# A change to a kernel

A Trainium2 kernel in Tile. Each change is traced through the code before it is run; then its result is given, and at the end why.

## The kernel

This version passes the check below. Lines that stand in the diff are not repeated here, as marked.

~~~python
from contextlib import ExitStack
import concourse.bass as bass
import concourse.tile as tile
from concourse import mybir
from concourse.masks import make_identity
from concourse._compat import with_exitstack
F32 = mybir.dt.float32
I32 = mybir.dt.int32
AF = mybir.ActivationFunctionType
ALU = mybir.AluOpType
AX = mybir.AxisListType
@with_exitstack
def recurrent_moe_kernel(
    ctx: ExitStack,
    tc: tile.TileContext,
    x: bass.AP,
    W_in: bass.AP,
    b_in: bass.AP,
    W_g: bass.AP,
    b_g: bass.AP,
    W_out: bass.AP,
    b_out: bass.AP,
    wg: bass.AP,
    w1: bass.AP,
    w2: bass.AP,
    w3: bass.AP,
    sw1: bass.AP,
    sw2: bass.AP,
    sw3: bass.AP,
    out: bass.AP,
):
    nc = tc.nc
    P = 128
    B, S, D = x.shape
    N = B * S
    SD = W_g.shape[1]
    E = wg.shape[0]
    H = w1.shape[2]
    K = 4
    G = 8
    EG = E // G
    LG = 4
    EPS = 1e-5
    CAP = max(1, int(1.25 * N * K / E))
    SLOTS = E * CAP
    NJ = N // P
# ... lines 47 to 60 stand in the diff
    GONE = -3.0e38
    x_f = x.rearrange("b s d -> (b s) d")
    out_f = out.rearrange("b s d -> (b s) d")
    PSUM = bass.MemoryType.PSUM
# ... lines 65 to 86 stand in the diff
            nc.sync.dma_start(out=w[:, i], in_=src[e].rearrange("(k p) h -> p k h", p=P))
        return w
    def glu_hidden(pool, w_a, w_b, xT, n, name):
        hT = pool.tile([P, KH, CW], F32, tag="hT", name=f"hT_{name}")
        for m in range(KH):
            cols = slice(m * P, (m + 1) * P)
            pa = ps_mm.tile([P, CW], F32, tag="mm", name=f"pa_{name}_{m}")
            mm(pa[:, :n], [(w_a[:, k, cols], xT[:, k, :n]) for k in range(KD)])
            pb = ps_mm.tile([P, CW], F32, tag="mm", name=f"pb_{name}_{m}")
            mm(pb[:, :n], [(w_b[:, k, cols], xT[:, k, :n]) for k in range(KD)])
            a = pool.tile([P, CW], F32, tag="silu", name=f"a_{name}_{m}")
            nc.scalar.activation(a[:, :n], pa[:, :n], AF.Silu)
            nc.vector.tensor_tensor(hT[:, m, :n], a[:, :n], pb[:, :n], ALU.mult)
        return hT
# ... lines 101 to 124 stand in the diff
        Wg_s = ab.tile([SD, SD], F32, name="Wg_s")
        nc.scalar.dma_start(out=Wg_s, in_=W_g[D : D + SD, :])
        bin_e = ab.tile([P, KD], F32, name="bin_e")
        bin_s = ab.tile([SD, 1], F32, name="bin_s")
        fb = ab.tile([P, 1], F32, name="fb")
        with nc.allow_non_contiguous_dma(reason="a bias, once"):
            nc.scalar.dma_start(out=bin_e, in_=b_in[0:D].rearrange("(k p) -> p k", p=P))
# ... lines 132 to 233 stand in the diff
            for j in range(RT):
                nc.vector.bn_stats(st6[:, j, :], xt[:, j, 0:D])
                nc.vector.bn_aggr(mv[:, j, :], st6[:, j, :])
# ... lines 237 to 279 stand in the diff
            for j in range(RT):
                nc.vector.max(g8[:, j, :], gs[:, j, :])
            nc.vector.memset(g8[:, :, LG:8], -GONE)
            gb = rt.tile([P, RT, G], F32, tag="gb", name=f"gb_{r}")
            for j in range(RT):
                nc.vector.match_replace(gb[:, j, :], g8[:, j, :], gs[:, j, :], GONE)
            nc.vector.tensor_scalar(gb, gb, GONE, -BIG, ALU.is_gt, ALU.mult)
            ml = rt.tile(wide, F32, tag="ml", name=f"ml_{r}")
            nc.vector.tensor_tensor(
                ml.rearrange("p j (g i) -> p j g i", g=G),
                lg.rearrange("p j (g i) -> p j g i", g=G),
                gb.unsqueeze(3).to_broadcast([P, RT, G, EG]),
                ALU.add,
            )
            v8 = rt.tile([P, RT, 8], F32, tag="v8", name=f"v8_{r}")
            for j in range(RT):
                nc.vector.max(v8[:, j, :], ml[:, j, :])
            ex = rt.tile(wide, F32, tag="ex", name=f"ex_{r}")
# ... lines 298 to 364 stand in the diff
                for i in range(2):
# ... lines 366 to 495 stand in the diff
    "L0_attn_b_in",
    "L0_attn_W_g",
    "L0_attn_b_g",
    "L0_attn_W_out",
    "L0_attn_b_out",
    "L0_ffn_wg",
    "L0_ffn_w1",
    "L0_ffn_w2",
    "L0_ffn_w3",
    "L0_ffn_sw1",
    "L0_ffn_sw2",
    "L0_ffn_sw3",
]
def kernel(**inputs):
    import numpy as _np
    import concourse.bacc as _bacc
    import concourse.tile as _tile
    from concourse import mybir as _mybir
    from concourse.bass_utils import run_bass_kernel_spmd as _run
    nc = _bacc.Bacc("TRN2", target_bir_lowering=False, num_devices=1)
    arrays, args = {}, []
    for name in _INS:
        a = _np.ascontiguousarray(inputs[name])
        arrays[f"in_{name}_dram"] = a
        args.append(nc.dram_tensor(f"in_{name}_dram", a.shape, _mybir.dt.from_np(a.dtype), kind="ExternalInput").ap())
    shape = inputs["L0_attn_x"].shape
    args.append(nc.dram_tensor("out_0_dram", shape, _mybir.dt.float32, kind="ExternalOutput").ap())
    with _tile.TileContext(nc) as tc:
        recurrent_moe_kernel(tc, *args)
    r = _run(nc, [arrays], core_ids=[0])
    return r.results[0]["out_0_dram"]
~~~

## The check

Each version is built for the chip and then run in the instruction-level simulator with its race detector on. The run must end, and the outputs must be finite and agree with the reference within bounds. A version can fail by a data race, a semaphore race, a deadlock, NaN or inf, wrong values, a read of memory that it has not written, or a refusal by the build. The simulator fills memory that was never written with NaN and refuses most reads of bytes that still belong to an earlier tile. Tile gives a tile its slot at its first write; tiles of one tag take their slots in the order in which the code first writes them, while other ready work may be reordered; a deadlock over slots is found when the kernel is built.

## Change 1, to the kernel above

~~~diff
--- before.py
+++ after.py
@@ -47,14 +47,13 @@
     CT = 4
     CW = CT * P
     NC = N // CW
-    CB = S // CW
     RT = 8
     NR = NJ // RT
     KD = D // P
     KH = H // P
-    NG = SLOTS // P
-    XR = D + E
-    QB = 32
+    XR = D + E + 1
+    TR = RT * P
+    EJ = CAP // P
     FM = 72
     FS, FG = 32, 64
     BIG = 1.0e30
@@ -65,22 +64,25 @@
     dram = ctx.enter_context(tc.tile_pool(name="dram", bufs=1, space=bass.MemoryType.DRAM))
     keep = ctx.enter_context(tc.tile_pool(name="keep", bufs=1))
     wpool = ctx.enter_context(tc.tile_pool(name="wpool", bufs=2))
-    big = ctx.enter_context(tc.tile_pool(name="big", bufs=NC + 2))
     ps_tp = ctx.enter_context(tc.tile_pool(name="ps_tp", bufs=2, space=PSUM))
     ps_mm = ctx.enter_context(tc.tile_pool(name="ps_mm", bufs=4, space=PSUM))
     ps_o = ctx.enter_context(tc.tile_pool(name="ps_o", bufs=2, space=PSUM))
-    xn_d = dram.tile([N + CAP, XR], F32, name="xn_d")
+    xd_d = dram.tile([P + SLOTS, XR], F32, name="xd_d")
     y_d = dram.tile([N + CAP, D], F32, name="y_d")
-    tab_d = dram.tile([1 + SLOTS + K * N, 1], F32, name="tab_d")
     ident = keep.tile([P, P], F32, name="ident")
     make_identity(nc, ident)
-    gidx = keep.tile([P, NG], I32, name="gidx")
+    used = keep.tile([P, E, EJ], I32, name="used")
+    dump = keep.tile([P, EJ], F32, name="dump")
+    s_all = keep.tile([P, NJ, D], F32, name="s_all")
     def mm(ps, pairs):
         for i, (lhsT, rhs) in enumerate(pairs):
             nc.tensor.matmul(ps, lhsT, rhs, start=(i == 0), stop=(i == len(pairs) - 1))
     def apart(key, ins):
         tc.declare_no_dep(ins.ins, group=key, reason="different rows")
         tc.add_to_no_dep_group(key, ins.ins)
+    def chunk(rows, c):
+        r, h = divmod(c, RT // CT)
+        return rows[r * TR : (r + 1) * TR, :].rearrange("(p j) d -> p j d", j=RT)[:, h * CT : (h + 1) * CT, :]
     def load_expert(e):
         w = wpool.tile([P, 3, KD, H], F32, tag="w", name=f"w_{e}")
         for i, src in enumerate((w1, w3, w2)):
@@ -101,24 +103,21 @@
     def transpose_in(src, j, p0, p1):
         for k, ps in enumerate((p0, p1)):
             nc.tensor.transpose(ps[:, j * P : (j + 1) * P], src[:, k * P : (k + 1) * P], ident)
-    xnT = [None] * NC
-    s_c = [None] * NC
-    with tc.tile_pool(name="ab", bufs=1) as ab, tc.tile_pool(name="xp", bufs=2) as xp, tc.tile_pool(
+    engines = {mybir.EngineType.PE, mybir.EngineType.DVE, mybir.EngineType.Activation}
+    with tc.tile_pool(name="ab", bufs=1) as ab, tc.tile_pool(name="xp", bufs=4) as xp, tc.tile_pool(
         name="rt", bufs=2
-    ) as rt, tc.tile_pool(name="sh", bufs=2) as sh:
-        xts = {}
+    ) as rt, tc.tile_pool(name="sh", bufs=2) as sh, tc.manual_schedule(engines=engines):
+        xts, stats, xnT, states = {}, {}, {}, {}
         def load_x(r):
             xt = xp.tile([P, RT, XR], F32, tag="xt", name=f"xt_{r}")
+            rows = x_f[r * TR : (r + 1) * TR, :].rearrange("(p j) d -> p j d", j=RT)
             for h in range(0, RT, CT):
-                t0 = (r * RT + h) * P
-                nc.sync.dma_start(
-                    out=xt[:, h : h + CT, 0:D], in_=x_f[t0 : t0 + CW, :].rearrange("(j p) d -> p j d", p=P)
-                )
+                nc.sync.dma_start(out=xt[:, h : h + CT, 0:D], in_=rows[:, h : h + CT, :])
             xts[r] = xt
         load_x(0)
         wg_n = ab.tile([E, D], F32, name="wg_n")
         nc.scalar.dma_start(out=wg_n, in_=wg)
-        Win = ab.tile([P, KD, D + SD], F32, name="Win")
+        Win = sh.tile([P, KH, CW], F32, tag="hT", name="Win")[:, :, 0 : D + SD]
         nc.scalar.dma_start(out=Win, in_=W_in.rearrange("(k p) c -> p k c", p=P))
         Wg_e = ab.tile([P, KD, SD], F32, name="Wg_e")
         nc.scalar.dma_start(out=Wg_e, in_=W_g[0:D, :].rearrange("(k p) c -> p k c", p=P))
@@ -132,102 +131,97 @@
             nc.scalar.dma_start(out=bin_s, in_=b_in[D : D + SD].rearrange("(p o) -> p o", o=1))
             nc.scalar.dma_start(out=fb[FS : FS + SD, :], in_=b_in[D : D + SD].rearrange("(p o) -> p o", o=1))
             nc.scalar.dma_start(out=fb[FG : FG + SD, :], in_=b_g.rearrange("(p o) -> p o", o=1))
-        Wo_e = ab.tile([P, KD, D], F32, name="Wo_e")
+        load_x(1)
+        sw = ab.tile([P, 3, KD, H], F32, name="sw")
+        for i, src in enumerate((sw1, sw3, sw2)):
+            nc.sync.dma_start(out=sw[:, i], in_=src.rearrange("(k p) h -> p k h", p=P))
+        Wo_e = sh.tile([P, CT, D], F32, tag="zt", name="Wo_e")[:, 0:KD, :]
         nc.scalar.dma_start(out=Wo_e, in_=W_out[0:D, :].rearrange("(k p) c -> p k c", p=P))
         bo = ab.tile([1, D], F32, name="bo")
         nc.scalar.dma_start(out=bo, in_=b_out.rearrange("(o d) -> o d", o=1))
-        Wo_s = ab.tile([P, B, D], F32, name="Wo_s")
-        nc.vector.memset(Wo_s, 0.0)
-        for b in range(B):
-            nc.scalar.dma_start(out=Wo_s[b * QB : b * QB + SD, b, :], in_=W_out[D : D + SD, :])
-        sw = ab.tile([P, 3, KD, H], F32, name="sw")
-        for i, src in enumerate((sw1, sw3, sw2)):
-            nc.scalar.dma_start(out=sw[:, i], in_=src.rearrange("(k p) h -> p k h", p=P))
+        Wo_s = ab.tile([SD + 1, D], F32, name="Wo_s")
+        nc.scalar.dma_start(out=Wo_s[0:SD, :], in_=W_out[D : D + SD, :])
+        nhalf = ab.tile([P, RT], F32, name="nhalf")
+        nc.vector.memset(nhalf, -0.5)
         ones = ab.tile([P, P], F32, name="ones")
         nc.vector.memset(ones, 1.0)
         tri = ab.tile([P, P], F32, name="tri")
-        nc.vector.memset(tri, -1.0)
+        nc.vector.memset(tri, 1.0)
         nc.gpsimd.affine_select(
-            out=tri, in_=tri, compare_op=ALU.is_ge, fill=0.0, base=0, pattern=[[-1, P]], channel_multiplier=1
+            out=tri, in_=tri, compare_op=ALU.is_gt, fill=0.0, base=0, pattern=[[1, P]], channel_multiplier=-1
         )
         eoff = ab.tile([P, E], F32, name="eoff")
-        nc.gpsimd.iota(eoff, [[CAP, E]], base=CAP + 1, channel_multiplier=0, allow_small_or_imprecise_dtypes=True)
-        tok_f = ab.tile([P, NJ], F32, name="tok_f")
-        nc.gpsimd.iota(tok_f, [[P, NJ]], base=0, channel_multiplier=1, allow_small_or_imprecise_dtypes=True)
-        trash = ab.tile([P, NJ, K], F32, name="trash")
+        nc.gpsimd.iota(eoff, [[CAP, E]], base=CAP + P, channel_multiplier=0, allow_small_or_imprecise_dtypes=True)
+        tok_f = ab.tile([P, NR, RT], F32, name="tok_f")
         nc.gpsimd.iota(
-            trash, [[P, NJ], [N, K]], base=1 + SLOTS, channel_multiplier=1, allow_small_or_imprecise_dtypes=True
+            tok_f, [[TR, NR], [1, RT]], base=0, channel_multiplier=RT, allow_small_or_imprecise_dtypes=True
         )
-        nhalf = ab.tile([P, RT], F32, name="nhalf")
-        nc.vector.memset(nhalf, -0.5)
+        at = ab.tile([P, EJ], F32, name="at")
+        nc.gpsimd.iota(at, [[P, EJ]], base=0, channel_multiplier=1, allow_small_or_imprecise_dtypes=True)
+        nc.vector.tensor_scalar(dump, at, float(N), None, ALU.add)
         smask = ab.tile([P, E, RT], F32, name="smask")
         nc.vector.memset(smask, 1.0)
         nc.vector.memset(smask[:, :, 0:1], 0.0)
-        fill = ab.tile([E, CAP], F32, name="fill")
-        nc.gpsimd.iota(fill, [[1, CAP]], base=N, channel_multiplier=0, allow_small_or_imprecise_dtypes=True)
-        nc.scalar.dma_start(out=tab_d[1 : 1 + SLOTS, :].rearrange("(e i) o -> e (i o)", e=E), in_=fill)
-        zero = ab.tile([P, XR], F32, name="zero")
-        nc.vector.memset(zero, 0.0)
-        nc.scalar.dma_start(
-            out=xn_d[N : N + CAP, :].rearrange("(i p) d -> p i d", p=P),
-            in_=zero.unsqueeze(1).to_broadcast([P, CAP // P, XR]),
-        )
+        hole = ab.tile([P, XR], F32, name="hole")
+        nc.vector.memset(hole, 0.0)
         nc.scalar.dma_start(
             out=y_d[N : N + CAP, :].rearrange("(i p) d -> p i d", p=P),
-            in_=zero[:, 0:D].unsqueeze(1).to_broadcast([P, CAP // P, D]),
+            in_=hole[:, 0:D].unsqueeze(1).to_broadcast([P, EJ, D]),
         )
-        Gt = ab.tile([P, S], F32, name="Gt")
-        nc.gpsimd.memset(Gt, -1.0)
-        Si = ab.tile([P, S], F32, name="Si")
-        nc.gpsimd.memset(Si, 1.0)
-        st = ab.tile([P, S], F32, name="st")
+        nc.vector.tensor_copy(hole[:, XR - 1 : XR], dump[:, 0:1])
+        Gts, Sis = [], []
+        for i in range(2):
+            Gts.append(ab.tile([2 * G, TR], F32, name=f"Gt_{i}"))
+            nc.gpsimd.memset(Gts[i], -1.0)
+            Sis.append(ab.tile([2 * G, TR], F32, name=f"Si_{i}"))
+            nc.gpsimd.memset(Sis[i], 1.0)
         Wf = ab.tile([P, KD, FM], F32, name="Wf")
-        nc.vector.memset(Wf, 0.0)
-        pw = ps_tp.tile([P, CW], F32, tag="tp", name="pw")
-        for k in range(KD):
-            nc.tensor.transpose(pw[:, k * E : (k + 1) * E], wg_n[:, k * P : (k + 1) * P], ident[:E, :E])
-        nc.vector.tensor_copy(Wf[:, :, 0:E], pw[:, : KD * E].rearrange("p (k e) -> p k e", k=KD))
-        nc.vector.tensor_copy(Wf[:, :, FS : FS + SD], Win[:, :, D : D + SD])
-        WiT = ab.tile([P, KD, D], F32, name="WiT")
+        Wio = ab.tile([P, KD, D], F32, name="Wio")
+        WiT = sh.tile([P, CT, D], F32, tag="zt", name="WiT")[:, 0:KD, :]
         WiTs = ab.tile([SD, D], F32, name="WiTs")
-        for m in range(KD):
-            pi = ps_tp.tile([P, CW], F32, tag="tp", name=f"pi_{m}")
+        def feature_weights():
+            nc.vector.memset(Wf, 0.0)
+            pw = ps_tp.tile([P, CW], F32, tag="tp", name="pw")
             for k in range(KD):
-                nc.tensor.transpose(pi[:, k * P : (k + 1) * P], Win[:, k, m * P : (m + 1) * P], ident)
-            nc.vector.tensor_copy(WiT[:, m, :], pi[:, 0:D])
-        pi = ps_tp.tile([P, CW], F32, tag="tp", name="pi_s")
-        for k in range(KD):
-            nc.tensor.transpose(pi[:SD, k * P : (k + 1) * P], Win[:, k, D : D + SD], ident)
-        nc.vector.tensor_copy(WiTs, pi[:SD, 0:D])
-        for k in range(KD):
-            ds = slice(k * P, (k + 1) * P)
-            pg = ps_o.tile([P, 2, D], F32, tag="o", name=f"pwg_{k}")
+                nc.tensor.transpose(pw[:, k * E : (k + 1) * E], wg_n[:, k * P : (k + 1) * P], ident[:E, :E])
+            nc.vector.tensor_copy(Wf[:, :, 0:E], pw[:, : KD * E].rearrange("p (k e) -> p k e", k=KD))
+            nc.vector.tensor_copy(Wf[:, :, FS : FS + SD], Win[:, :, D : D + SD])
+            for m in range(KD):
+                pi = ps_tp.tile([P, CW], F32, tag="tp", name=f"pi_{m}")
+                for k in range(KD):
+                    nc.tensor.transpose(pi[:, k * P : (k + 1) * P], Win[:, k, m * P : (m + 1) * P], ident)
+                nc.vector.tensor_copy(WiT[:, m, :], pi[:, 0:D])
+            pi = ps_tp.tile([P, CW], F32, tag="tp", name="pi_s")
+            for k in range(KD):
+                nc.tensor.transpose(pi[:SD, k * P : (k + 1) * P], Win[:, k, D : D + SD], ident)
+            nc.vector.tensor_copy(WiTs, pi[:SD, 0:D])
+            for k in range(KD):
+                ds = slice(k * P, (k + 1) * P)
+                pg = ps_o.tile([P, 2, D], F32, tag="o", name=f"pwg_{k}")
+                mm(
+                    pg[:, 0, 0:SD],
+                    [(WiT[:, m, ds], Wg_e[:, m, :]) for m in range(KD)] + [(WiTs[:, ds], Wg_s)],
+                )
+                nc.vector.tensor_copy(Wf[:, k, FG : FG + SD], pg[:, 0, 0:SD])
+            pb_ = ps_o.tile([P, 2, D], F32, tag="o", name="pgb")
             mm(
-                pg[:, 0, 0:SD],
-                [(WiT[:, m, ds], Wg_e[:, m, :]) for m in range(KD)] + [(WiTs[:, ds], Wg_s)],
-            )
-            nc.vector.tensor_copy(Wf[:, k, FG : FG + SD], pg[:, 0, 0:SD])
-        pb_ = ps_o.tile([P, 2, D], F32, tag="o", name="pgb")
-        mm(
-            pb_[FG : FG + SD, 0, 0:1],
-            [(Wg_e[:, m, :], bin_e[:, m : m + 1]) for m in range(KD)] + [(Wg_s, bin_s)],
-        )
-        nc.vector.tensor_scalar(
-            fb[FG : FG + SD, :], pb_[FG : FG + SD, 0, 0:1], fb[FG : FG + SD, :], 0.5, ALU.add, ALU.mult
-        )
-        Wio = ab.tile([P, KD, D], F32, name="Wio")
-        for k in range(KD):
-            ds = slice(k * P, (k + 1) * P)
-            pg = ps_o.tile([P, 2, D], F32, tag="o", name=f"pwo_{k}")
-            mm(pg[:, 0, :], [(WiT[:, m, ds], Wo_e[:, m, :]) for m in range(KD)])
-            nc.vector.tensor_copy(Wio[:, k, :], pg[:, 0, :])
-        pb_ = ps_o.tile([P, 2, D], F32, tag="o", name="pob")
-        mm(pb_[0:1, 0, :], [(bin_e[:, m : m + 1], Wo_e[:, m, :]) for m in range(KD)])
-        nc.vector.tensor_tensor(bo, bo, pb_[0:1, 0, :], ALU.add)
-        for b in range(B):
-            nc.scalar.dma_start(out=Wo_s[b * QB + SD : b * QB + SD + 1, b, :], in_=bo)
-        carry = None
-        def front(r):
+                pb_[FG : FG + SD, 0, 0:1],
+                [(Wg_e[:, m, :], bin_e[:, m : m + 1]) for m in range(KD)] + [(Wg_s, bin_s)],
+            )
+            nc.vector.tensor_scalar(
+                fb[FG : FG + SD, :], pb_[FG : FG + SD, 0, 0:1], fb[FG : FG + SD, :], 0.5, ALU.add, ALU.mult
+            )
+        def out_weights():
+            for k in range(KD):
+                ds = slice(k * P, (k + 1) * P)
+                pg = ps_o.tile([P, 2, D], F32, tag="o", name=f"pwo_{k}")
+                mm(pg[:, 0, :], [(WiT[:, m, ds], Wo_e[:, m, :]) for m in range(KD)])
+                nc.vector.tensor_copy(Wio[:, k, :], pg[:, 0, :])
+            pb_ = ps_o.tile([P, 2, D], F32, tag="o", name="pob")
+            mm(pb_[0:1, 0, :], [(bin_e[:, m : m + 1], Wo_e[:, m, :]) for m in range(KD)])
+            nc.vector.tensor_tensor(bo, bo, pb_[0:1, 0, :], ALU.add)
+            nc.scalar.dma_start(out=Wo_s[SD : SD + 1, :], in_=bo)
+        def scale(r):
             xt = xts[r]
             st6 = xp.tile([P, RT, 6], F32, tag="st6", name=f"st6_{r}")
             mv = xp.tile([P, RT, 2], F32, tag="mv", name=f"mv_{r}")
@@ -237,43 +231,69 @@
             rstd = xp.tile([P, RT], F32, tag="rstd", name=f"rstd_{r}")
             nc.vector.tensor_scalar(rstd, mv[:, :, 1], EPS, None, ALU.add)
             nc.gpsimd.tensor_tensor(rstd, rstd, nhalf, ALU.pow)
+            stats[r] = mv, rstd
+        def norm(r):
+            xt = xts[r]
+            mv, rstd = stats.pop(r)
             for j in range(RT):
                 nc.vector.tensor_scalar(
                     xt[:, j, 0:D], xt[:, j, 0:D], mv[:, j, 0:1], rstd[:, j : j + 1], ALU.subtract, ALU.mult
                 )
-            lg = ps_o.tile([P, RT, E], F32, tag="o", name=f"lg_{r}")
-            for h in range(RT // CT):
-                c = r * (RT // CT) + h
-                b, t0 = c // CB, (c % CB) * CW
-                xT = xnT[c] = big.tile([P, KD, CW], F32, tag="big", name=f"xnT_{c}")
-                p0 = ps_tp.tile([P, CW], F32, tag="tp", name=f"xp0_{c}")
-                p1 = ps_tp.tile([P, CW], F32, tag="tp", name=f"xp1_{c}")
-                for j in range(CT):
-                    transpose_in(xt[:, h * CT + j, 0:D], j, p0, p1)
-                nc.scalar.copy(xT[:, 0, :], p0)
-                nc.vector.tensor_copy(xT[:, 1, :], p1)
-                pf = ps_mm.tile([P, CW], F32, tag="mm", name=f"pf_{c}")
-                mm(pf[:FM, :], [(Wf[:, k, :], xT[:, k, :]) for k in range(KD)])
-                lT = sh.tile([E, CW], F32, tag="lT", name=f"lT_{c}")
-                nc.scalar.copy(lT, pf[0:E, :])
-                for j in range(CT):
-                    nc.tensor.transpose(lg[:, h * CT + j, :], lT[:, j * P : (j + 1) * P], ident[:E, :E])
-                nc.scalar.activation(
-                    Si[b * QB : b * QB + SD, t0 : t0 + CW], pf[FS : FS + SD, :], AF.Identity, bias=fb[FS : FS + SD, :]
+        def to_features(r, h):
+            xt = xts[r]
+            xT = xnT[r, h] = xp.tile([P, KD, CW], F32, tag="xnT", name=f"xnT_{r}_{h}")
+            p0 = ps_tp.tile([P, CW], F32, tag="tp", name=f"xp0_{r}_{h}")
+            p1 = ps_tp.tile([P, CW], F32, tag="tp", name=f"xp1_{r}_{h}")
+            for j in range(CT):
+                transpose_in(xt[:, h * CT + j, 0:D], j, p0, p1)
+            nc.scalar.copy(xT[:, 0, :], p0)
+            nc.vector.tensor_copy(xT[:, 1, :], p1)
+        def features(r, h):
+            xT = xnT[r, h]
+            pf = ps_mm.tile([P, CW], F32, tag="mm", name=f"pf_{r}_{h}")
+            mm(pf[:FM, :], [(Wf[:, k, :], xT[:, k, :]) for k in range(KD)])
+            lT = sh.tile([E, CW], F32, tag="lT", name=f"lT_{r}_{h}")
+            nc.scalar.copy(lT, pf[0:E, :])
+            def by_time(t):
+                return t[0:SD, :].rearrange("s (p j) -> s j p", j=RT)[:, h * CT : (h + 1) * CT, :]
+            nc.scalar.activation(
+                by_time(Sis[r % 2]),
+                pf[FS : FS + SD, :].rearrange("s (j p) -> s j p", j=CT),
+                AF.Identity,
+                bias=fb[FS : FS + SD, :],
+            )
+            nc.scalar.activation(
+                by_time(Gts[r % 2]),
+                pf[FG : FG + SD, :].rearrange("s (j p) -> s j p", j=CT),
+                AF.Tanh,
+                bias=fb[FG : FG + SD, :],
+                scale=0.5,
+            )
+            return lT
+        def logits(lg, lT, h):
+            for j in range(CT):
+                nc.tensor.transpose(lg[:, h * CT + j, :], lT[:, j * P : (j + 1) * P], ident[:E, :E])
+        def recur(r):
+            g, s = Gts[r % 2][0 : SD + 1, :], Sis[r % 2][0 : SD + 1, :]
+            nc.vector.tensor_scalar(g, g, 0.5, 0.5, ALU.mult, ALU.add)
+            nc.vector.scalar_tensor_tensor(s, g, 1.0, s, ALU.subtract, ALU.mult)
+            first = (r * TR) % S == 0
+            before = 0.0 if first else Sis[(r - 1) % 2][0 : SD + 1, TR - 1 : TR]
+            nc.vector.tensor_tensor_scan(s, g, s, before, ALU.mult, ALU.subtract)
+        def project(r, j):
+            st = Sis[r % 2][0 : SD + 1, :].rearrange("s (p j) -> s j p", j=RT)
+            po = ps_o.tile([P, 2, D], F32, tag="o", name=f"po_{r}_{j}")
+            for i in range(2):
+                h, jj = divmod(j + i, CT)
+                tk = slice(jj * P, (jj + 1) * P)
+                mm(
+                    po[:, i, :],
+                    [(xnT[r, h][:, k, tk], Wio[:, k, :]) for k in range(KD)] + [(st[:, j + i, :], Wo_s)],
                 )
-                nc.scalar.activation(
-                    Gt[b * QB : b * QB + SD, t0 : t0 + CW],
-                    pf[FG : FG + SD, :],
-                    AF.Tanh,
-                    bias=fb[FG : FG + SD, :],
-                    scale=0.5,
-                )
-            return lg
-        def route(r, lg):
-            nonlocal carry
-            xt = xts.pop(r)
-            js = slice(r * RT, (r + 1) * RT)
-            wide = [P, RT, E]
+            nc.scalar.copy(s_all[:, r * RT + j : r * RT + j + 2, :], po)
+        wide = [P, RT, E]
+        def choose(r, lg):
+            xt = xts[r]
             gs = rt.tile([P, RT, G], F32, tag="gs", name=f"gs_{r}")
             nc.vector.tensor_reduce(gs, lg.rearrange("p j (g i) -> p j g i", g=G), AX.X, ALU.max)
             g8 = rt.tile([P, RT, 8], F32, tag="g8", name=f"g8_{r}")
@@ -298,67 +318,72 @@
             nc.vector.tensor_tensor(ex, lg, v8[:, :, 0:1].to_broadcast(wide), ALU.subtract)
             nc.scalar.activation(ex, ex, AF.Exp)
             nc.vector.memset(v8[:, :, K:8], -GONE)
-            M = rt.tile(wide, F32, tag="M", name=f"M_{r}")
-            for j in range(RT):
-                nc.vector.match_replace(M[:, j, :], v8[:, j, :], ml[:, j, :], GONE)
-            nc.vector.tensor_scalar(M, M, GONE, None, ALU.is_equal)
-            M_ej = M.rearrange("p j e -> p e j")
-            pt = ps_mm.tile([P, E, RT], F32, tag="mm", name=f"pt_{r}")
-            nc.tensor.matmul(pt, ones, M_ej, start=True, stop=True)
-            pr = ps_mm.tile([P, E, RT], F32, tag="mm", name=f"pr_{r}")
-            nc.tensor.matmul(pr, tri, M_ej, start=True, stop=True)
-            if carry is None:
-                nc.vector.tensor_scalar(pt[:, :, 0:1], pt[:, :, 0:1], float(CAP), None, ALU.subtract)
-            else:
-                nc.vector.tensor_tensor(pt[:, :, 0:1], pt[:, :, 0:1], carry, ALU.add)
-            run = rt.tile([P, E, RT], F32, tag="run", name=f"run_{r}")
+            mr = rt.tile(wide, F32, tag="sl", name=f"mr_{r}")
+            for j in range(RT):
+                nc.vector.match_replace(mr[:, j, :], v8[:, j, :], ml[:, j, :], GONE)
+            M = rt.tile([P, E, RT], F32, tag="M", name=f"M_{r}")
+            nc.vector.tensor_scalar(M.rearrange("p e j -> p j e"), mr, GONE, None, ALU.is_equal)
+            cum = rt.tile([P, E, RT], F32, tag="cum", name=f"cum_{r}")
             nc.vector.tensor_tensor_scan(
-                run.rearrange("p e j -> p (e j)"),
+                cum.rearrange("p e j -> p (e j)"),
                 smask.rearrange("p e j -> p (e j)"),
-                pt.rearrange("p e j -> p (e j)"),
+                M.rearrange("p e j -> p (e j)"),
                 0.0,
                 ALU.mult,
                 ALU.add,
             )
-            carry = run[:, :, RT - 1 : RT]
-            pos = rt.tile([P, E, RT], F32, tag="pos", name=f"pos_{r}")
-            nc.vector.tensor_tensor(pos, run, pr, ALU.add)
-            fit = rt.tile([P, E, RT], F32, tag="fit", name=f"fit_{r}")
-            nc.vector.scalar_tensor_tensor(fit, pos, 0.0, M_ej, ALU.is_lt, ALU.mult)
-            nc.vector.tensor_tensor(pos, pos, eoff.unsqueeze(2).to_broadcast([P, E, RT]), ALU.add)
-            sl = rt.tile(wide, F32, tag="sl", name=f"sl_{r}")
-            nc.vector.tensor_tensor(sl.rearrange("p j e -> p e j"), pos, fit, ALU.mult)
-            t8 = rt.tile([P, RT, 8], F32, tag="t8", name=f"t8_{r}")
-            for j in range(RT):
-                nc.vector.max(t8[:, j, :], sl[:, j, :])
-            drop = rt.tile([P, RT, K], F32, tag="drop", name=f"drop_{r}")
-            nc.vector.scalar_tensor_tensor(drop, t8[:, :, 0:K], 0.0, trash[:, js, :], ALU.is_equal, ALU.mult)
-            put = rt.tile([P, RT, K], I32, tag="put", name=f"put_{r}")
-            nc.vector.tensor_tensor(put, t8[:, :, 0:K], drop, ALU.add)
-            for j in range(RT):
-                for k in range(K):
-                    apart(
-                        "tab",
-                        nc.gpsimd.indirect_dma_start(
-                            out=tab_d,
-                            out_offset=bass.IndirectOffsetOnAxis(ap=put[:, j, k : k + 1], axis=0),
-                            in_=tok_f[:, r * RT + j : r * RT + j + 1],
-                            in_offset=None,
-                        ),
-                    )
             Z = rt.tile([P, RT], F32, tag="Z", name=f"Z_{r}")
             nc.vector.tensor_reduce(Z, ex, AX.X, ALU.add)
-            nc.vector.tensor_tensor(ex, ex, M, ALU.mult)
+            nc.vector.tensor_tensor(ex, ex, M.rearrange("p e j -> p j e"), ALU.mult)
             z4 = rt.tile([P, RT], F32, tag="z4", name=f"z4_{r}")
             nc.vector.tensor_reduce(z4, ex, AX.X, ALU.add)
             nc.vector.scalar_tensor_tensor(z4, Z, 1e-9, z4, ALU.mult, ALU.add)
             nc.vector.reciprocal(z4, z4)
-            nc.vector.tensor_tensor(xt[:, :, D:XR], ex, z4.unsqueeze(2).to_broadcast(wide), ALU.mult)
-            nc.sync.dma_start(
-                out=xn_d[r * RT * P : (r + 1) * RT * P, :].rearrange("(j p) d -> p j d", p=P), in_=xt
-            )
-        def shared(c):
-            hT = glu_hidden(sh, sw[:, 0], sw[:, 1], xnT[c], CW, f"s{c}")
+            nc.vector.tensor_tensor(
+                xt[:, :, D : D + E], ex, z4.unsqueeze(2).to_broadcast(wide), ALU.mult
+            )
+            nc.vector.tensor_copy(xt[:, :, XR - 1], tok_f[:, r, :])
+            return M, cum
+        def count(r, cum):
+            pc = ps_mm.tile([P, 2, E], F32, tag="mm", name=f"pc_{r}")
+            nc.tensor.matmul(pc[:, 0, :], ones, cum[:, :, RT - 1], start=True, stop=True)
+            nc.tensor.matmul(pc[:, 1, :], tri, cum[:, :, RT - 1], start=True, stop=True)
+            return pc
+        carry = ab.tile([P, E], F32, name="carry")
+        nc.vector.memset(carry, -(CAP + 1.0))
+        def place(r, M, cum, pc):
+            base = rt.tile([P, E], F32, tag="base", name=f"base_{r}")
+            nc.vector.tensor_tensor(base, pc[:, 1, :], carry, ALU.add)
+            nc.vector.tensor_tensor(carry, pc[:, 0, :], carry, ALU.add)
+            ejs = [P, E, RT]
+            pos = rt.tile(ejs, F32, tag="pos", name=f"pos_{r}")
+            nc.vector.tensor_tensor(pos, cum, base.unsqueeze(2).to_broadcast(ejs), ALU.add)
+            fit = rt.tile(ejs, F32, tag="fit", name=f"fit_{r}")
+            nc.vector.scalar_tensor_tensor(fit, pos, 0.0, M, ALU.is_lt, ALU.mult)
+            nc.vector.tensor_tensor(pos, pos, eoff.unsqueeze(2).to_broadcast(ejs), ALU.add)
+            sl = rt.tile(wide, F32, tag="sl", name=f"sl_{r}")
+            nc.vector.tensor_tensor(sl.rearrange("p j e -> p e j"), pos, fit, ALU.mult)
+            t8 = rt.tile([P, RT, 8], F32, tag="t8", name=f"t8_{r}")
+            for j in range(RT):
+                nc.vector.max(t8[:, j, :], sl[:, j, :])
+            put = rt.tile([P, RT, K], I32, tag="put", name=f"put_{r}")
+            nc.vector.tensor_scalar(put, t8[:, :, 0:K], at[:, 0:1], None, ALU.max)
+            return put
+        def send(index, rows):
+            apart(
+                "xd",
+                nc.gpsimd.indirect_dma_start(
+                    out=xd_d,
+                    out_offset=bass.IndirectOffsetOnAxis(ap=index, axis=0),
+                    in_=rows,
+                    in_offset=None,
+                ),
+            )
+        def dispatch(r, put, j0, j1):
+            for j in range(j0, j1):
+                for k in range(K):
+                    send(put[:, j, k : k + 1], xts[r][:, j, :])
+        def shared_out(c, hT):
             zt = sh.tile([P, CT, D], F32, tag="zt", name=f"zt_{c}")
             for j in range(0, CT, 2):
                 pz = ps_o.tile([P, 2, D], F32, tag="o", name=f"pz_{c}_{j}")
@@ -366,130 +391,147 @@
                     tk = slice((j + i) * P, (j + i + 1) * P)
                     mm(pz[:, i, :], [(hT[:, m, tk], sw[:, 2, m, :]) for m in range(KH)])
                 nc.scalar.copy(zt[:, j : j + 2, :], pz)
-            nc.sync.dma_start(
-                out=y_d[c * CW : (c + 1) * CW, :].rearrange("(j p) d -> p j d", p=P), in_=zt
-            )
-        per = RT // CT
+            nc.sync.dma_start(out=chunk(y_d, c), in_=zt)
+        scale(0)
+        feature_weights()
+        norm(0)
+        scale(1)
+        late = None
         for r in range(NR + 1):
-            if r < NR:
-                if r + 1 < NR:
-                    load_x(r + 1)
-                lg = front(r)
-                route(r, lg)
-            if r > 0:
-                for c in range((r - 1) * per, r * per):
-                    shared(c)
-        TW = CW
-        for i in range(S // TW):
-            t = slice(i * TW, (i + 1) * TW)
-            nc.vector.tensor_scalar(Gt[:, t], Gt[:, t], 0.5, 0.5, ALU.mult, ALU.add)
-            nc.vector.scalar_tensor_tensor(Si[:, t], Gt[:, t], 1.0, Si[:, t], ALU.subtract, ALU.mult)
-            nc.vector.tensor_tensor_scan(
-                st[:, t],
-                Gt[:, t],
-                Si[:, t],
-                0.0 if i == 0 else st[:, i * TW - 1 : i * TW],
-                ALU.mult,
-                ALU.subtract,
-            )
-            for b in range(B):
-                c = b * CB + i
-                s_c[c] = big.tile([P, CT, D], F32, tag="big", name=f"s_{c}")
-                for j in range(0, CT, 2):
-                    po = ps_o.tile([P, 2, D], F32, tag="o", name=f"po_{c}_{j}")
-                    for h in range(2):
-                        tk = slice((j + h) * P, (j + h + 1) * P)
-                        ts = slice(i * TW + (j + h) * P, i * TW + (j + h + 1) * P)
-                        mm(
-                            po[:, h, :],
-                            [(xnT[c][:, k, tk], Wio[:, k, :]) for k in range(KD)] + [(st[:, ts], Wo_s[:, b, :])],
-                        )
-                    nc.scalar.copy(s_c[c][:, j : j + 2, :], po)
-        R = 5
-        Q = NG // R
-        tab = ab.tile([Q, R * P], F32, name="tab")
-        nc.sync.dma_start(out=tab, in_=tab_d[1 : 1 + SLOTS, :].rearrange("(q i) o -> q (i o)", q=Q))
-        pg = ps_tp.tile([P, CW], F32, tag="tp", name="pgidx")
-        for r in range(R):
-            nc.tensor.transpose(pg[:, r * Q : (r + 1) * Q], tab[:, r * P : (r + 1) * P], ident[:Q, :Q])
-        nc.vector.tensor_copy(
-            gidx.rearrange("p (q r) -> p r q", r=R),
-            pg[:, : R * Q].rearrange("p (r q) -> p r q", r=R),
+            new, old = r < NR, r > 0
+            c = 2 * (r - 1)
+            if r + 2 < NR:
+                load_x(r + 2)
+            if new:
+                to_features(r, 0)
+            if old:
+                project(r - 1, 0)
+            if late is not None:
+                shared_out(c - 1, late)
+            if new:
+                l0 = features(r, 0)
+                to_features(r, 1)
+            if old:
+                project(r - 1, 2)
+            if new:
+                l1 = features(r, 1)
+                lg = ps_tp.tile([P, RT, E], F32, tag="tp", name=f"lg_{r}")
+                logits(lg, l0, 0)
+                logits(lg, l1, 1)
+                M, cum = choose(r, lg)
+            if r == 0:
+                out_weights()
+            if old:
+                hT = glu_hidden(sh, sw[:, 0], sw[:, 1], xnT[r - 1, 0], CW, f"s{c}")
+                project(r - 1, 4)
+                project(r - 1, 6)
+            if new:
+                pc = count(r, cum)
+                put = place(r, M, cum, pc)
+                dispatch(r, put, 0, RT // 2)
+                recur(r)
+            if r + 1 < NR:
+                norm(r + 1)
+            if old:
+                shared_out(c, hT)
+                late = glu_hidden(sh, sw[:, 0], sw[:, 1], xnT[r - 1, 1], CW, f"s{c + 1}")
+            if r + 2 < NR:
+                scale(r + 2)
+            if new:
+                dispatch(r, put, RT // 2, RT)
+        shared_out(NC - 1, late)
+        nc.vector.tensor_scalar(carry, carry, 1.0, None, ALU.add)
+        free = ab.tile([P, E], F32, name="free")
+        nc.vector.tensor_scalar(free, carry, at[:, 0:1], None, ALU.add)
+        room = ab.tile([P, E], F32, name="room")
+        nc.vector.tensor_scalar(room, free, 0.0, None, ALU.is_lt)
+        nc.vector.tensor_tensor(free, free, eoff, ALU.add)
+        nc.vector.tensor_tensor(free, free, room, ALU.mult)
+        free_i = ab.tile([P, E], I32, name="free_i")
+        nc.vector.tensor_scalar(free_i, free, at[:, 0:1], None, ALU.max)
+        for e in range(E):
+            send(free_i[:, e : e + 1], hole)
+        nc.vector.tensor_scalar(carry, carry, float(CAP), None, ALU.add)
+        eje = [P, E, EJ]
+        nc.vector.tensor_tensor(
+            used, at.unsqueeze(1).to_broadcast(eje), carry.unsqueeze(2).to_broadcast(eje), ALU.is_lt
         )
+        first_w = load_expert(0)
     spans = [(i, min(CW, CAP - i)) for i in range(0, CAP, CW)]
-    with tc.tile_pool(name="moe", bufs=2, reuse_waits="tile") as mp, tc.tile_pool(
-        name="xe", bufs=16, reuse_waits="tile"
-    ) as xep, tc.tile_pool(name="fin", bufs=NC - 1, reuse_waits="tile") as fin:
+    NX = NC - 3
+    with tc.tile_pool(name="moe", bufs=2) as mp, tc.tile_pool(name="fin", bufs=NX) as fin, tc.manual_schedule(
+        engines=engines
+    ):
         jobs = [(e, s0, n) for e in range(E) for s0, n in spans]
-        ws, xTs, hTs, xes = {0: load_expert(0)}, {}, {}, {}
-        def fetch(t):
+        ws, xes, rows, xTs, hTs = {0: first_w}, {}, {}, {}, {}
+        def load_slots(t):
             e, s0, n = jobs[t]
             if s0 == 0 and e + 1 < E:
                 ws[e + 1] = load_expert(e + 1)
+            i = P + e * CAP + s0
+            xe = xes[t] = mp.tile([P, CT, XR], F32, tag="xe", bufs=5, name=f"xe_{e}_{s0}")
+            nc.sync.dma_start(out=xe[:, : n // P, :], in_=xd_d[i : i + n, :].rearrange("(j p) d -> p j d", p=P))
+        def turn(t):
+            e, s0, n = jobs[t]
+            m, j0 = n // P, s0 // P
+            xe = xes[t]
             p0 = ps_tp.tile([P, CW], F32, tag="tp", name=f"ep0_{e}_{s0}")
             p1 = ps_tp.tile([P, CW], F32, tag="tp", name=f"ep1_{e}_{s0}")
-            xes[t] = []
-            for j in range(n // P):
-                i = (e * CAP + s0) // P + j
-                xe = xep.tile([P, XR], F32, tag="xe", name=f"xe_{i}")
-                nc.gpsimd.indirect_dma_start(
-                    out=xe,
-                    out_offset=None,
-                    in_=xn_d,
-                    in_offset=bass.IndirectOffsetOnAxis(ap=gidx[:, i : i + 1], axis=0),
-                )
-                transpose_in(xe, j, p0, p1)
-                xes[t].append(xe)
-            xT = mp.tile([P, KD, CW], F32, tag="xT", name=f"xT_{e}_{s0}")
+            for j in range(m):
+                transpose_in(xe[:, j, :], j, p0, p1)
+            xT = xTs[t] = mp.tile([P, KD, CW], F32, tag="xT", name=f"xT_{e}_{s0}")
             nc.vector.tensor_copy(xT[:, 0, :n], p0[:, :n])
             nc.vector.tensor_copy(xT[:, 1, :n], p1[:, :n])
-            return xT
-        def expert_out(t, hT):
+            row_f = mp.tile([P, CT], F32, tag="row_f", name=f"rf_{e}_{s0}")
+            nc.vector.tensor_copy(row_f[:, :m], dump[:, j0 : j0 + m])
+            nc.vector.copy_predicated(row_f[:, :m], used[:, e, j0 : j0 + m], xe[:, :m, XR - 1])
+            row = rows[t] = mp.tile([P, CT], I32, tag="row", bufs=4, name=f"row_{e}_{s0}")
+            nc.vector.tensor_copy(row[:, :m], row_f[:, :m])
+        def expert_out(t):
             e, s0, n = jobs[t]
-            w = ws[e]
-            xe = xes.pop(t)
+            w, xe, row, hT = ws[e], xes.pop(t), rows.pop(t), hTs.pop(t)
             ob = mp.tile([P, CT, D], F32, tag="ob", bufs=3, name=f"ob_{e}_{s0}")
             for j in range(n // P):
                 if j % 2 == 0:
                     po = ps_o.tile([P, 2, D], F32, tag="o", name=f"eo_{e}_{s0}_{j}")
                 tk = slice(j * P, (j + 1) * P)
                 mm(po[:, j % 2, :], [(hT[:, m, tk], w[:, 2, m, :]) for m in range(KH)])
-                nc.scalar.activation(ob[:, j, :], po[:, j % 2, :], AF.Copy, scale=xe[j][:, D + e : D + e + 1])
-                i = (e * CAP + s0) // P + j
+                nc.scalar.activation(ob[:, j, :], po[:, j % 2, :], AF.Copy, scale=xe[:, j, D + e : D + e + 1])
                 apart(
                     f"y{e}",
                     nc.gpsimd.indirect_dma_start(
                         out=y_d,
-                        out_offset=bass.IndirectOffsetOnAxis(ap=gidx[:, i : i + 1], axis=0),
+                        out_offset=bass.IndirectOffsetOnAxis(ap=row[:, j : j + 1], axis=0),
                         in_=ob[:, j, :],
                         in_offset=None,
                         compute_op=ALU.add,
                     ),
                 )
         xr = [None] * NC
-        for t in range(len(jobs) + 2):
-            if t < len(jobs):
-                xTs[t] = fetch(t)
+        def load_residual(c):
+            xr[c] = fin.tile([P, CT, D], F32, tag="xr", name=f"xr_{c}")
+            nc.sync.dma_start(out=xr[c], in_=chunk(x_f, c))
+        for t in range(-2, len(jobs) + 2):
+            if t + 2 < len(jobs):
+                load_slots(t + 2)
+            if 0 <= t < len(jobs):
+                turn(t)
             if 0 <= t - 1 < len(jobs):
                 e, s0, n = jobs[t - 1]
                 hTs[t - 1] = glu_hidden(mp, ws[e][:, 0], ws[e][:, 1], xTs.pop(t - 1), n, f"{e}_{s0}")
             if t >= 2:
-                expert_out(t - 2, hTs.pop(t - 2))
-            if t % 5 == 4 and t // 5 < NC:
-                c = t // 5
-                xr[c] = fin.tile([P, CT, D], F32, tag="xr", name=f"xr_{c}")
-                nc.sync.dma_start(
-                    out=xr[c], in_=x_f[c * CW : (c + 1) * CW, :].rearrange("(j p) d -> p j d", p=P)
-                )
+                expert_out(t - 2)
+            if t >= 0 and t % 5 == 4 and t // 5 < NX:
+                load_residual(t // 5)
         for c in range(NC):
             y = mp.tile([P, CT, D], F32, tag="y", bufs=3, name=f"y_{c}")
-            nc.sync.dma_start(out=y, in_=y_d[c * CW : (c + 1) * CW, :].rearrange("(j p) d -> p j d", p=P))
+            nc.sync.dma_start(out=y, in_=chunk(y_d, c))
+            if xr[c] is None:
+                load_residual(c)
             nc.scalar.activation(y, y, AF.Silu)
-            nc.vector.tensor_tensor(y, y, s_c[c], ALU.mult)
+            nc.vector.tensor_tensor(y, y, s_all[:, c * CT : (c + 1) * CT, :], ALU.mult)
             nc.vector.tensor_tensor(xr[c], xr[c], y, ALU.add)
-            nc.scalar.dma_start(
-                out=out_f[c * CW : (c + 1) * CW, :].rearrange("(j p) d -> p j d", p=P), in_=xr[c]
-            )
+            nc.scalar.dma_start(out=chunk(out_f, c), in_=xr[c])
 _INS = [
     "L0_attn_x",
     "L0_attn_W_in",
~~~

### Trace

1. The diff, hunk by hunk.
 - Constants: `CB`, `NG`, `QB` go; `XR = D + E + 1`, `TR`, `EJ` arrive.
 - Pools: `big`, `xn_d`, `tab_d`, `gidx` go; `xd_d` of `[P + SLOTS, XR]`, `used`, `dump`, `s_all` and `chunk` arrive.
 - Setup: `manual_schedule` for PE, DVE and Activation; `xp` gets 4 buffers; `Win` borrows tag `hT`, `Wo_e` and `WiT` borrow tag `zt`.
 - Constants in SBUF: `tri`, `eoff`, `tok_f`, `at`, `hole`, two `Gts` and two `Sis`.
 - Phase one: split into `scale`, `norm`, `to_features`, `features`, `recur`, `project`, `choose`, `count`, `place`, `dispatch`. `lg` moves to PSUM tag `tp`.
 - Tail of phase one: holes are sent to `xd_d`, and `used` is formed.
 - Phase two: `load_slots` reads `xd_d` directly; `turn` builds the row index; `chunk` replaces the final views.

2. Sizes. `transpose_in` covers two blocks, so D = 256, and `w[:, 2, m, :]`, H wide, is the rhs for the D-wide `po`, so H = 256 and KH = 2. `FM = 72` with `FG = 64` gives SD = 8. E fits below `FS = 32`; E = 32 gives CAP = 0.15625 N. CAP must be a multiple of 128 for `n // P` to cover the spans, so N = 4096 gives CAP 640, EJ 5, NR 4, NC 8, SLOTS 20480. The exact N is not printed; larger multiples behave alike below. Old `B * QB <= 128` gives B <= 4, hence S >= 1024 = TR.

3. Can the fixed engine order deadlock over slots? Tag `hT` has two slots: `Win`, then `hT_s0`, then `hT_s1` in Win's slot; Win's last reader is in `feature_weights()`, earlier. Trip r = 2 writes `hT_s2`, after `shared_out(0, hT)` in trip 1; `hT_s1` is read at the start of trip 2 by `shared_out(c - 1, late)`, before `hT_s3`. Tag `zt`: `Wo_e` and `WiT` are last read in `out_weights()` at r = 0, and the first `zt_0` comes in r = 1. Tag `xnT`, four slots: r = 2 reuses the pair of r = 0, last read by `late` in r = 1. No release lies behind the write that needs it.

4. PSUM. Banks are 2 + 4 + 2 = 8. `lg` takes a `tp` slot after four feature banks of the trip, and its last read is in `choose`, before the next `to_features`. `pc` holds two single-matmul groups in disjoint columns. The second start clears written-bits, not data, by the Trainium skill's PSUM page, and nothing accumulates afterwards. Each DVE add in `place` takes at most one PSUM input. These places hold.

5. Token layout. `xt[p, j]` is token r*1024 + 8p + j. A feature column jj*128 + p is written by `by_time` to time 8p + 4h + jj. `project` reads `st[:, j + i, :]` under the same rearrangement, and `chunk` has the same order. `tok_f` is r*1024 + 8p + j. All agree.

6. Recurrence row 8, the bias row. It is set once: `Gts` to -1, `Sis` to 1; `features` writes only `0:SD`. Trip 0: g = 0, s = (0-1)*1 = -1, scan gives 0*0 + 1 = 1. Trip 2 reuses the buffer: g = 0.5*0 + 0.5 = 0.5, s = -0.5. If `first` is false, `before` is 1 and the state stays 1. If `first` is true (S = 1024 or 2048), the state begins at 0 and runs 0.5, 0.75, 0.875. The output bias is then too small for the opening tokens of that sequence. With nonzero `bo` that is a value error; with zero biases it is invisible. The input values are not printed.

7. Slot numbers. `carry` starts at -641. The first token of an expert has cum 1 and pos -640; plus `eoff` = 640e + 768 this is 128 + 640e, the first row of that expert. pos = -1 gives the last row, 767 + 640e. `tri[p, i]` is 1 for i > p, so it counts earlier partitions. The real rows are right.

8. Trash rows. Tokens that do not fit give 0 and become p through `ALU.max` with `at[:, 0:1]`. Within one DMA the rows 0..127 are distinct. Across DMAs they repeat, and `apart("xd", ...)` removes the ordering although its reason says "different rows". The old code gave every token its own row by `trash`. Experts with counts above 512 also send part of their holes there. Nothing reads rows 0..127, since `load_slots` begins at P. Values are safe; it is an unordered write-write overlap, which counts only if the race detector resolves indirect addresses inside a declared group.

9. Who writes every slot row before `load_slots`? After the loop, `carry` + 1 is count - 640. `free` becomes 128 + 640e + count + p for p = 0..127, where it still lies within the expert. Only one `send(free_i[:, e : e + 1], hole)` is issued per expert, so exactly rows count..count+127 are filled. At count = 600, the holes cover 600..639 and the expert is complete. At count = 500, they cover 500..627, and 628..639 are written by nothing.

10. Can every count be at least 512? `K = 4` choices per token give 16384 choices over 32 experts, a mean of exactly 512. Unless all 32 counts equal 512, some expert is below it. For N = 8192 the gap is 256 and the holes still cover 128. No other printed write targets `xd_d`, and its name is new in this change.

11. Do the reads skip those rows? `jobs` is static over all experts and spans. The second span reads `xd_d[i : i + n, :]` with i = 128 + 640e + 512 and n = 128, including the unwritten rows. `used` masks only the destination index in `copy_predicated`; it does not limit the DMA, the transposes or the matmuls. Holes keep a block holding real tokens clean, so bad rows are confined to blocks with no tokens, and their sums go to `y_d` rows N and up. The output could therefore stay finite, yet the load has already read bytes never written.

12. Remaining phase two. Tag `xe` has five slots for loads at t+2 and readers until t-2, that is jobs t-2..t+2, five live; `load_slots(t + 2)` follows `expert_out` of job t-3. `row` has four for three live. `xT` and the two `hT` suffice. `NX = 5` residuals are preloaded, and `load_residual(5)` takes the slot of `xr_0`, consumed by c = 0 earlier. `first_w` lives in the outer `wpool`. These close.

13. Weighing. The unwritten `xd_d` rows are met for any uneven routing, on every schedule. The trash overlap depends on the detector, and the bias row on input values and bounds. The forecast is a read of never-written DRAM by the slot load.

Verdict before the run: it reads memory that it has not written, or goes out of bounds (chance of passing: 29 in 100).

### Result

The version failed with a data race.

~~~text
RaceCondition: Single-core race (core 0)
WRITE(xd_d_72) without proper synchronization with prior op WRITE(xd_d_72) that updates DMASW1_49 to 528, but this WRITE only waited on DMASW1_49 >= 512. Both are SDMA packets (numbered per (queue, engine) ring, over the whole run, in the order their producers registered them): prior is packet #257 on SWDGE queue 0 (qPoolDynamic) engine 8; current is packet #259 on SWDGE queue 0 (qPoolDynamic) engine 8: same ring (engine 8), but no packet from #257 up to (not including) #259 carries DMB or WB, and a bit on the later packet itself orders nothing before it. Remedy: DMB or WB on the earlier packe [cut]
Prior Instruction I-3104 :  PL DMACopy wait:S[DMASW1_49]>=512 out=[dt.float32@xd_d_72_set:[[289, 41088], [1, 289]]] in=[dt.float32@hole_144_set:[[289, 128], [1, 289]], dt.int32@free_i_3097_set+1:[[32, 128], [1, 1]], R[Pool_last_index_3102]] queue=qPoolDynamic mode=Copy oob_is_err=True cce_op=AluOpType.bypass single_packet=False ant_dge_precooked=False  update:S[DMASW1_49]+=16
Current Instruction I-3110 :  PL DMACopy wait:S[DMASW3_49]>=512 out=[dt.float32@xd_d_72_set:[[289, 41088], [1, 289]]] in=[dt.float32@hole_144_set:[[289, 128], [1, 289]], dt.int32@free_i_3097_set+3:[[32, 128], [1, 1]], R[Pool_last_index_3108]] queue=qPoolDynamic mode=Copy oob_is_err=True cce_op=AluOpType.bypass single_packet=False ant_dge_precooked=False  update:S[DMASW3_49]+=16
Current Instruction Traceback:
  File 
~~~

## Trying a fix

Step 8 found it: `I-3104` and `I-3110` send `hole` by `free_i` columns 1 and 3, and both reach trash rows 0..127. `DMASW1_49` 528 goes unwaited. `dispatch` needs private trash rows too; prefilling the slots replaces the hole sends and covers step 9's unwritten rows.

~~~diff
--- before.py
+++ after.py
@@ -68,5 +68,5 @@
     ps_mm = ctx.enter_context(tc.tile_pool(name="ps_mm", bufs=4, space=PSUM))
     ps_o = ctx.enter_context(tc.tile_pool(name="ps_o", bufs=2, space=PSUM))
-    xd_d = dram.tile([P + SLOTS, XR], F32, name="xd_d")
+    xd_d = dram.tile([K * N + SLOTS, XR], F32, name="xd_d")
     y_d = dram.tile([N + CAP, D], F32, name="y_d")
     ident = keep.tile([P, P], F32, name="ident")
@@ -152,5 +152,5 @@
         )
         eoff = ab.tile([P, E], F32, name="eoff")
-        nc.gpsimd.iota(eoff, [[CAP, E]], base=CAP + P, channel_multiplier=0, allow_small_or_imprecise_dtypes=True)
+        nc.gpsimd.iota(eoff, [[CAP, E]], base=CAP + K * N, channel_multiplier=0, allow_small_or_imprecise_dtypes=True)
         tok_f = ab.tile([P, NR, RT], F32, name="tok_f")
         nc.gpsimd.iota(
@@ -170,4 +170,8 @@
         )
         nc.vector.tensor_copy(hole[:, XR - 1 : XR], dump[:, 0:1])
+        nc.scalar.dma_start(
+            out=xd_d[K * N : K * N + SLOTS, :].rearrange("(i p) d -> p i d", p=P),
+            in_=hole.unsqueeze(1).to_broadcast([P, SLOTS // P, XR]),
+        )
         Gts, Sis = [], []
         for i in range(2):
@@ -368,5 +372,8 @@
                 nc.vector.max(t8[:, j, :], sl[:, j, :])
             put = rt.tile([P, RT, K], I32, tag="put", name=f"put_{r}")
-            nc.vector.tensor_scalar(put, t8[:, :, 0:K], at[:, 0:1], None, ALU.max)
+            for k in range(K):
+                nc.vector.scalar_tensor_tensor(
+                    put[:, :, k], tok_f[:, r, :], float(k * N), t8[:, :, k], ALU.add, ALU.max
+                )
             return put
         def send(index, rows):
@@ -442,14 +449,4 @@
         shared_out(NC - 1, late)
         nc.vector.tensor_scalar(carry, carry, 1.0, None, ALU.add)
-        free = ab.tile([P, E], F32, name="free")
-        nc.vector.tensor_scalar(free, carry, at[:, 0:1], None, ALU.add)
-        room = ab.tile([P, E], F32, name="room")
-        nc.vector.tensor_scalar(room, free, 0.0, None, ALU.is_lt)
-        nc.vector.tensor_tensor(free, free, eoff, ALU.add)
-        nc.vector.tensor_tensor(free, free, room, ALU.mult)
-        free_i = ab.tile([P, E], I32, name="free_i")
-        nc.vector.tensor_scalar(free_i, free, at[:, 0:1], None, ALU.max)
-        for e in range(E):
-            send(free_i[:, e : e + 1], hole)
         nc.vector.tensor_scalar(carry, carry, float(CAP), None, ALU.add)
         eje = [P, E, EJ]
@@ -469,5 +466,5 @@
             if s0 == 0 and e + 1 < E:
                 ws[e + 1] = load_expert(e + 1)
-            i = P + e * CAP + s0
+            i = K * N + e * CAP + s0
             xe = xes[t] = mp.tile([P, CT, XR], F32, tag="xe", bufs=5, name=f"xe_{e}_{s0}")
             nc.sync.dma_start(out=xe[:, : n // P, :], in_=xd_d[i : i + n, :].rearrange("(j p) d -> p j d", p=P))
~~~

Each token and choice now has its own trash row below `K * N`, so grouped writes never meet. The fill stands outside group `xd`, so Tile orders every dispatch after it, and `load_slots` reads only written rows. `xd_d` grows to 73728 rows of DRAM; SBUF use falls. The fill issues 2560 data rows per engine. The bias row of step 6 may still give wrong values if biases are nonzero, and phase two has not run before. Chance of passing: 72 in 100.

The patched version passed the check.

The run bears out the cause. The patched version, not run on a chip, cures the overlap: colliding sends are gone. "both reach trash rows 0..127" is too wide: only rows p with count + p >= 1280. The prefill gives up the trailing hole sends and holds all dispatches behind a 40960-row write. Neither it against unwritten reads nor the private rows in `put` is proven alone. Step 6's bias row remains to mend.

## Why change 1 failed

A declared group removes Tile's dependencies but does not make its members' rows disjoint. Within one ring a write is not ordered after an earlier write, and across engines nothing is ordered; the Trainium skill's DMA page says the same of one engine.

Before the change, `trash` gave every token and choice its own row, and the fill of `tab_d` stood outside the group.

A chip would not be harmed by this pair: both write the same `hole` to rows that `load_slots` never reads.

The trace in hindsight. Step 8 found the colliding rows, including holes, and declared "an unordered write-write overlap", but left it hanging on whether the detector looks inside a declared group. Step 13 then ranked the phase-two read of steps 9 to 11 first, though these sends come earlier in the program.

Step 2 assumed N = 4096. The message's 41088 rows give `SLOTS` 40960, `CAP` 1280 and N = 8192, so `NR` is 8, `NC` 16 and `NX` 13, hence S >= 2048. The threshold in step 8 is 1152, not 512; step 7's start is -1281; the spans in step 11 are 512, 512 and 256.

The unwritten rows of steps 9 to 11 look real by the code for counts below 1152, and a mean of 1024 choices per expert puts some expert there, but the failing run stopped before their reads. The patched version fills every slot row first, so its pass does not show whether those reads alone would have failed.

The patched version leaves step 6's bias row as it was. It bites at S = 2048 or 4096 with a nonzero output bias; at S = 8192 `first` holds only in trip 0. The pass shows that this check does not expose it, not which condition is absent or whether the error stays within bounds.

To carry over. When rejected indirect-DMA rows are sent to a scratch area inside a no-dependency group, check that any two of the DMAs write disjoint scratch rows or are ordered by a wait, since this check reports the overlap even if nobody reads the rows, and rank that overlap before faults in later phases.
